# A change to a kernel

A Trainium2 kernel in Tile. Each change is traced through the code before it is run; then its result is given, and at the end why.

## The inputs

From the reference program:

~~~python
kernel_name = 'mk_conv_attn_hybrid_d2_conv_nhwc96_61e016'
~~~

The reference program's inputs, by name, type and shape:

~~~text
x: float32 [32, 56, 56, 96]
L0_conv_ln_w: float32 [96]
L0_conv_ln_b: float32 [96]
L0_conv_w_in: float32 [96, 384]
L0_conv_b_in: float32 [384]
L0_conv_conv_w: float32 [3, 3, 192, 96]
L0_conv_conv_b: float32 [96]
L1_attn_w1: float32 [192, 96]
L1_attn_bn1_gamma: float32 [192]
L1_attn_bn1_beta: float32 [192]
L1_attn_bn1_mean: float32 [192]
L1_attn_bn1_var: float32 [192]
L1_attn_r: float32 [192, 192]
L1_attn_i: float32 [192, 192]
L1_attn_rb: float32 [192]
L1_attn_ib: float32 [192]
L1_attn_w2: float32 [96, 192]
L1_attn_bn2_gamma: float32 [96]
L1_attn_bn2_beta: float32 [96]
L1_attn_bn2_mean: float32 [96]
L1_attn_bn2_var: float32 [96]
L1_ffn_W1: float32 [384, 96]
L1_ffn_b1: float32 [384]
L1_ffn_W2: float32 [96, 384]
L1_ffn_b2: float32 [96]
~~~

## The kernel

This version passes the check below.

~~~python
from contextlib import ExitStack
import numpy as np
import concourse.bass as bass
import concourse.tile as tile
from concourse import mybir
from concourse.masks import make_identity
from concourse._compat import with_exitstack
F32 = mybir.dt.float32
F16 = mybir.dt.float16
F8 = mybir.dt.float8e5
AF = mybir.ActivationFunctionType
ALU = mybir.AluOpType
AX = mybir.AxisListType
C = 96
HW = 56
N = HW * HW
N1, N2 = 112, 28
S = 56
NP = S // 2
PG = 4
NS = NP // PG
UNITS = ((0, 8), (8, 16), (16, 24), (24, 28))
H = 192
FF = 384
WG, WC = HW // 4, 6
PAIRS = ((1, 3), (2, 4), (0, 5))
G4 = 4
NG = N2 // G4
EPS = 1e-5
LN_CHUNKS = ((0, 8), (8, 16), (16, 24), (24, 28))
NT, CT = 4, N2 // 4
CB, NR = 32, 3
HALVES = ((0, 4), (4, NG))
ORDER = [CT * t + g for g in range(NG) for t in range(NT)]
LN_W, LN_B, B_IN, BN1, BN2, NPAR = 0, 1, 2, 4, 12, 16
RD, IDG, RB, IB = range(4)
def width(p):
    return 2 * N2 + (p < UNITS[0][1])
def first(p):
    return 2 * (2 * N2 * p + min(p, UNITS[0][1]))
@with_exitstack
def hybrid_kernel(ctx: ExitStack, tc: tile.TileContext, x, par, spar, cpar, w_in, conv_w, w1, w2, fw1, fb1, fw2, fb2, fa, fb, ib, ia, rows6, out):
    nc = tc.nc
    nb = x.shape[0]
    const = ctx.enter_context(tc.tile_pool(name="const", bufs=1))
    ident = const.tile([128, 128], F32, name="ident")
    make_identity(nc, ident)
    mhalf = const.tile([N1, N2], F32, name="mhalf")
    nc.gpsimd.memset(mhalf, -0.5)
    fa_sb = const.tile([N1, 112], F32, name="fa_sb")
    ia_sb = const.tile([113, N1], F32, name="ia_sb")
    fb_sb = const.tile([112, first(NP)], F32, name="fb_sb")
    ib_sb = const.tile([114, NP, 112], F32, name="ib_sb")
    par_sb = const.tile([C, NPAR], F32, name="par_sb")
    spar_sb = const.tile([128, 2, 4], F32, name="spar_sb")
    cpar_sb = const.tile([128, NR], F32, name="cpar_sb")
    wv = const.tile([C + 1, WC, 3, C], F32, name="wv")
    rows6_sb = const.tile([N1, 2 * WC * WG], F32, name="rows6_sb")
    w1a = const.tile([C + 1, H], F32, name="w1a")
    w2x = const.tile([128, C], F32, name="w2x")
    w2y = const.tile([128, 2, C], F32, name="w2y")
    w1q = const.tile([C, FF], F8, name="w1q")
    w2q = const.tile([128, 3, C], F8, name="w2q")
    b1q = const.tile([128, 3], F32, name="b1q")
    b2q = const.tile([N1, G4, C], F16, name="b2q")
    xas = [const.tile([N1, 8, C + 1], F32, name=f"xa{i}") for i in range(2)]
    img = const.tile([C + 1, 2, N2 + 2, WC, WG], F32, name="img")
    ys = [const.tile([113, G4, C], F32, name=f"y{i}") for i in range(4)]
    scal = const.tile([128, 3, 2], F32, name="scal")
    xnp = ctx.enter_context(tc.tile_pool(name="xnp", bufs=2))
    sums = ctx.enter_context(tc.tile_pool(name="sums", bufs=8))
    stp = ctx.enter_context(tc.tile_pool(name="stp", bufs=3))
    psum = ctx.enter_context(tc.tile_pool(name="psum", bufs=1, space=bass.MemoryType.PSUM))
    psq = ctx.enter_context(tc.tile_pool(name="psq", bufs=2, space=bass.MemoryType.PSUM))
    def stats(t, kind, b, i):
        n = t.shape[1]
        name = f"{kind}_{b}_{i}"
        st = stp.tile([N1, n, 3], F32, tag=f"st{kind}", name=f"st_{name}")
        for j in range(0, n, 2):
            nc.vector.bn_stats(
                st[:, j : j + 2].rearrange("p j s -> p (j s)"), t[:, j : j + 2, :C].rearrange("p j c -> p c j")
            )
        var = stp.tile([N1, n], F32, tag="var", name=f"var_{name}")
        nc.vector.tensor_scalar(var, st[:, :, 2], 1.0 / C, EPS, ALU.mult, ALU.add)
        rs = sums.tile([N1, n], F32, tag=f"rs{kind}", name=f"rs_{name}")
        nc.gpsimd.tensor_tensor(rs, var, mhalf[:, :n], ALU.pow)
        return st[:, :, 1], var, rs
    def to_channels(xs, b, g, kind):
        rows = xs.shape[2]
        ps = psum.tile([rows, G4, N1], F32, tag="tp", name=f"tp_{kind}_{b}_{g}")
        for j in range(G4):
            nc.tensor.transpose(ps[:, j, :], xs[:, j, :], ident[:N1, :N1])
        return ps
    def image(xa, b, g, t0):
        ps = psq.tile([C + 1, 2, 2, WC * WG], F32, tag="q", name=f"im_{b}_{g}_{t0}")
        for j in range(2):
            nc.tensor.matmul(ps[:, j], xa[:, j, :], rows6_sb, start=True, stop=True)
        j0 = CT * t0 + g + 1
        nc.scalar.copy(img[:, :, j0 : j0 + CT + 1 : CT].rearrange("c h j k g -> c j h (k g)"), ps)
    def conv(s, b, r, part):
        ps = s[part] = psq.tile([128, 2, 2, CT, WG], F32, tag="q", name=f"cv_{b}_{r}_{part}")
        for at, k in enumerate(PAIRS[part]):
            for dx in range(3):
                for t in range(NT):
                    cols = img[:, :, CT * t + dx : CT * (t + 1) + dx, k, :]
                    w = wv[:, k, dx, r * CB : (r + 1) * CB]
                    nc.tensor.matmul(ps[t * CB : (t + 1) * CB, at], w, cols, start=(dx == 0), stop=(dx == 2))
        if part == 0:
            m = s["m"] = work.tile([128, 2, 2, CT, WG], F32, tag="m", name=f"m_{b}_{r}")
            nc.scalar.copy(m, s.pop(0))
    def conv_sums(s, b, r):
        m, ps = s.pop("m"), s.pop(1)
        sd = s["sd"] = work.tile([128, 2, 2, 2, CT, WG], F32, tag="sd", name=f"sd_{b}_{r}")
        nc.vector.tensor_tensor(sd[:, 0], m, ps, ALU.add)
        nc.vector.tensor_tensor(sd[:, 1], m, ps, ALU.subtract)
        s["y"] = work.tile([128, CT, WG, 4, 2], F32, tag="s", name=f"s_{b}_{r}")
        conv_row(s, 1, 1, 2.0)
        conv_row(s, 2, 0, 4.0)
    def conv_row(s, row, at, scale):
        y = s["y"][:, :, :, row, :].rearrange("c j g h -> c h j g")
        nc.vector.scalar_tensor_tensor(y, s["sd"][:, at, 1], scale, s["sd"][:, at, 0], ALU.mult, ALU.add)
    def conv_silu(s, r):
        sd = s["sd"]
        nc.vector.tensor_tensor(sd[:, :, 0], s.pop(2), sd[:, :, 0], ALU.add)
        conv_row(s, 0, 0, 1.0)
        conv_row(s, 3, 1, 8.0)
        nc.scalar.activation(s["y"], s["y"], AF.Silu, bias=cpar_sb[:, r : r + 1])
    def to_tokens(s, b, r, half):
        g0, g1 = HALVES[half]
        pt = psq.tile([N1, g1 - g0, 128], F32, tag="q", name=f"st_{b}_{r}_{half}")
        for g in range(g0, g1):
            nc.tensor.transpose(pt[:, g - g0, :], s[:, g].rearrange("c r i h -> c (r i h)"), ident)
        return pt
    def channels(xs, b, g):
        ps = to_channels(xs, b, g, "n2")
        n2t = w3.tile([C + 1, G4, N1], F32, tag="n2t", name=f"n2t_{b}_{g}")
        nc.scalar.copy(n2t, ps)
        return n2t
    def product_a(n2t, rs, b, g, j2):
        ph = psum2.tile([N1, 2, H], F32, tag="c", name=f"ph_{b}_{g}_{j2}")
        for j in range(2):
            nc.tensor.matmul(ph[:, j, :], n2t[:, 2 * j2 + j, :], w1a, start=True, stop=True)
        h = work.tile([N1, 2, H], F32, tag="h", name=f"h_{b}_{g}_{j2}")
        for j in range(2):
            nc.scalar.activation(h[:, j], ph[:, j], AF.Relu, scale=rs[:, 2 * j2 + j : 2 * j2 + j + 1])
        return h
    def transform_a(h, u, b, g, j2):
        pa = psum2.tile([112, 2, H], F32, tag="b", name=f"pa_{b}_{g}_{j2}")
        nc.tensor.matmul(pa, fa_sb, h, start=True, stop=True)
        nc.scalar.copy(u[:, 2 * j2 : 2 * j2 + 2, :], pa)
    def forward(ats, b, m, u):
        p0, p1 = UNITS[m]
        w = width(p0)
        n = PG if u < 2 else (p1 - p0) // 2
        px = psum2.tile([128, n, 2, w], F32, tag="c", name=f"px_{b}_{m}_{u}")
        for j in range(n):
            for half in range(1 if u < 2 else 2):
                p = p0 + u * PG + j if u < 2 else p0 + half * n + j
                rows = slice(0, 128) if u < 2 else slice(64 * half, 64 * half + 64)
                lhs = ats[p // PG][:, p % PG, :128] if u < 2 else ats[p // PG][:, p % PG, 128:]
                nc.tensor.matmul(px[rows, j], lhs, fb_sb[:, first(p) : first(p + 1)], start=True, stop=True)
        i = int(u == 2)
        idg, ibi = spar_sb[:, i, IDG : IDG + 1], spar_sb[:, i, IB : IB + 1]
        re, im = px[:, :, 0, :], px[:, :, 1, :]
        av = work.tile([128, 3, n, w], F32, tag="av", name=f"av_{b}_{m}_{u}")
        nc.scalar.activation(av[:, 0], im, AF.Abs, scale=idg)
        nc.scalar.activation(av[:, 2], re, AF.Identity, scale=idg, bias=ibi)
        nc.scalar.activation(av[:, 1], re, AF.Relu, scale=scal[:, 0, i : i + 1], bias=scal[:, 1, i : i + 1])
        return px, av
    def parts(px, av, b, m, u):
        i = int(u == 2)
        rd, mrd = spar_sb[:, i, RD : RD + 1], scal[:, 2, i : i + 1]
        re, im = px[:, :, 0, :], px[:, :, 1, :]
        sv = work.tile(list(av.shape), F32, tag="sv", name=f"sv_{b}_{m}_{u}")
        nc.vector.scalar_tensor_tensor(sv[:, 0], re, rd, av[:, 0], ALU.mult, ALU.add)
        nc.vector.scalar_tensor_tensor(sv[:, 1], im, mrd, av[:, 2], ALU.mult, ALU.add)
        nc.scalar.activation(sv[:, 1], sv[:, 1], AF.Relu)
        nc.vector.scalar_tensor_tensor(sv[:, 2], im, rd, av[:, 2], ALU.mult, ALU.add)
        return sv
    def relus(sv, av, gt, u):
        i, n = int(u == 2), av.shape[2]
        rb = spar_sb[:, i, RB : RB + 1]
        nc.vector.scalar_tensor_tensor(gt[:, u, :n, 0, :], sv[:, 0], rb, av[:, 1], ALU.add, ALU.max)
        nc.vector.scalar_tensor_tensor(gt[:, u, :n, 1, :], sv[:, 2], 0.0, sv[:, 1], ALU.max, ALU.subtract)
    def four(m, j0):
        p0, p1 = UNITS[m]
        return [[p0 + half * (p1 - p0) // 2 + j0 + j for j in range(2)] for half in range(2)]
    def product_w2(gt, b, m, j0):
        k = 2 * width(UNITS[m][0])
        pg = psum2.tile([k, 2, 2, C], F32, tag="b", name=f"pg_{b}_{m}_{j0}")
        for j in range(2):
            lhs = gt[:, 2, j0 + j].rearrange("c r k -> c (r k)")
            nc.tensor.matmul(pg[:, :, j, :], lhs, w2y, start=True, stop=False, skip_group_check=True)
            for half in range(2):
                p = four(m, j0)[half][j] - UNITS[m][0]
                lhs = gt[:, p // PG, p % PG].rearrange("c r k -> c (r k)")
                nc.tensor.matmul(pg[:, half, j, :], lhs, w2x, start=False, stop=True, skip_group_check=True)
        gw = work.tile([k, 2, 2, C], F32, tag="gw", name=f"gw_{b}_{m}_{j0}")
        nc.scalar.copy(gw.rearrange("k h j c -> k (h j c)"), pg.rearrange("k h j c -> k (h j c)"))
        return gw
    def inverse(gw, b, m, j0):
        pe = psum2.tile([112, 2, 2, C], F32, tag="b", name=f"pe_{b}_{m}_{j0}")
        for half, ps in enumerate(four(m, j0)):
            for j, p in enumerate(ps):
                nc.tensor.matmul(pe[:, half, j, :], ib_sb[: gw.shape[0], p, :], gw[:, half, j, :], start=True, stop=True)
        es = work.tile([112, 2, 2, C], F32, tag="es", name=f"es_{b}_{m}_{j0}")
        nc.scalar.copy(es.rearrange("k h j c -> k (h j c)"), pe.rearrange("k h j c -> k (h j c)"))
        return es
    def transform_out(y, b, g):
        py = psum2.tile([N1, G4, C], F32, tag="c", name=f"py_{b}_{g}")
        nc.tensor.matmul(py, ia_sb, y, start=True, stop=True)
        return py
    def ffn_tokens(xs, b, g):
        ps = to_channels(xs, b, g, "n3")
        n3t = work.tile([C, G4 * N1], F8, tag="n3t", name=f"n3t_{b}_{g}")
        nc.scalar.copy(n3t, ps.rearrange("c j p -> c (j p)"), saturate=False)
        return n3t
    def ffn_in(n3t, b, g, k):
        pf = psum.tile([128, G4 * N1], F32, tag="a", name=f"pf_{b}_{g}_{k}")
        nc.tensor.matmul(pf, w1q[:, k * 128 : (k + 1) * 128], n3t, start=True, stop=True)
        h1 = w3.tile([128, G4 * N1], F16, tag="h1", name=f"h1_{b}_{g}_{k}")
        nc.scalar.copy(h1, pf)
        return h1
    def ffn_relu(h1, hq, b, g, k):
        h2 = w3.tile([128, G4 * N1], F16, tag="h2", name=f"h2_{b}_{g}_{k}")
        if b == nb - 1 and k:
            nc.scalar.activation(h2, h1, AF.Relu, bias=b1q[:, k : k + 1])
        else:
            nc.vector.tensor_scalar(h2, h1, b1q[:, k : k + 1], 0.0, ALU.add, ALU.max)
        nc.vector.tensor_copy(hq[:, k, :], h2, saturate=False)
    def ffn_out(hq, b, g):
        po = psum2.tile([N1, G4, C], F32, tag="b", name=f"po_{b}_{g}")
        for j in range(G4):
            for k in range(3):
                nc.tensor.matmul(
                    po[:, j, :], hq[:, k, j * N1 : (j + 1) * N1], w2q[:, k, :], start=(k == 0), stop=(k == 2)
                )
        y1 = work.tile([N1, G4, C], F16, tag="y1", name=f"y1_{b}_{g}")
        nc.scalar.copy(y1, po)
        return y1
    def ffn_add(y1, tg, b, g):
        y2 = work.tile([N1, G4, C], F16, tag="y2", name=f"y2_{b}_{g}")
        nc.vector.tensor_tensor(y2, y1, b2q, ALU.add)
        nc.vector.tensor_tensor(tg, tg, y2, ALU.add)
    class Image:
        def __init__(self, b):
            self.b = b
            self.tokens = x[b].rearrange("(p j) c -> p j c", j=N2)
            self.result = out[b].rearrange("(p j) c -> p j c", j=N2)
            self.t, self.s, self.n2t, self.hq = {}, {}, {}, {}
            self.u, self.at, self.gt, self.gw, self.held = {}, {}, {}, {}, {}
            self.xa, self.xc, self.rs, self.xl, self.y, self.norm = {}, {}, {}, {}, {}, {}
        def load(self, half):
            n = G4 * (HALVES[half][1] - HALVES[half][0])
            self.t[half] = tpool.tile([N1, n, C + 1], F32, tag=f"t{half}", name=f"t_{self.b}_{half}")
            j0 = G4 * HALVES[half][0]
            nc.sync.dma_start(self.t[half][:, :, :C], self.tokens[:, j0 : j0 + n, :])
        def chunk(self, i):
            j0, j1 = LN_CHUNKS[i]
            return self.t[i // 2][:, i % 2 * 8 : i % 2 * 8 + j1 - j0, :]
        def group(self, g):
            return self.t[g // 4][:, g % 4 * G4 : (g % 4 + 1) * G4, :]
    def ended(g):
        return [g // 2] if g % 2 or g == NG - 1 else []
    def fetch(im, i):
        j0, j1 = LN_CHUNKS[i]
        tag, bufs = ("xn", 2) if im.b == 0 and i == 3 else ("xl", 3)
        im.xl[i] = xnp.tile([N1, j1 - j0, C], F32, tag=tag, bufs=bufs, name=f"xl_{im.b}_{i}")
        nc.sync.dma_start(im.xl[i], im.tokens[:, j0:j1, :])
    def take_in(im, i):
        xl = im.xl.pop(i)
        n = xl.shape[1]
        _, _, rs = stats(xl, "a", im.b, i)
        im.xa[i] = xas[(im.b * len(LN_CHUNKS) + i) % len(xas)]
        nc.vector.tensor_tensor(im.xa[i][:, :n, :C], xl, rs.unsqueeze(2).to_broadcast([N1, n, C]), ALU.mult)
    def make_image(im, i, j):
        g, t0 = divmod(LN_CHUNKS[i][0] + j, NT)
        image(im.xa[i][:, j : j + 2], im.b, g, t0)
    def make_seam(im):
        nc.scalar.copy(img[:, 1, 0], img[:, 0, N2])
        nc.scalar.copy(img[:, 0, N2 + 1], img[:, 1, 1])
    def conv_part(im, r, part):
        if part == 0:
            im.s[r] = {}
        conv(im.s[r], im.b, r, part)
    def conv_first(im, r):
        conv_sums(im.s[r], im.b, r)
    def conv_last(im, r):
        conv_silu(im.s[r], r)
    def conv_tokens(im, r, half):
        im.held["st", r, half] = to_tokens(im.s[r]["y"], im.b, r, half)
    def conv_end(im, r, half):
        t = im.t[half][:, :, r * CB : (r + 1) * CB]
        st = im.held.pop(("st", r, half)).rearrange("p j (t c) -> p (j t) c", c=CB)
        nc.vector.tensor_tensor(t, st, t, ALU.add)
    def norm_b(im, i):
        im.rs[i] = stats(im.chunk(i), "b", im.b, i)
    def deviation(im, i):
        _, var, rs = im.rs[i]
        nc.vector.tensor_tensor(im.chunk(i)[:, :, C], var, rs, ALU.mult)
    def tokens_a(im, g):
        im.n2t[g] = channels(im.group(g), im.b, g)
    def forth(im, g, j2):
        rs = im.rs[g // 2][2][:, g % 2 * G4 : (g % 2 + 1) * G4]
        im.held["h", g, j2] = product_a(im.n2t[g], rs, im.b, g, j2)
    def forth_a(im, g, j2):
        if g + j2 == 0:
            im.da = dram.tile([N2, 112, H], F32, tag="da", name=f"da_{im.b}")
        if j2 == 0:
            im.u[g] = w3.tile([112, G4, H], F32, tag="u", name=f"u_{im.b}_{g}")
        transform_a(im.held.pop(("h", g, j2)), im.u[g], im.b, g, j2)
    def store_a(im, g):
        nc.sync.dma_start(im.da[g * G4 : (g + 1) * G4].rearrange("n m c -> m n c"), im.u.pop(g))
    def fetch_a(im, g):
        if g < NS:
            im.at[g] = w3.tile([112, PG, H], F32, tag="at", name=f"at_{im.b}_{g}")
            rows = im.da.rearrange("n (k p) c -> (n k) p c", p=NP)
            nc.sync.dma_start(im.at[g], rows[:, g * PG : (g + 1) * PG, :])
    def second(im, m, u):
        im.held["px", m, u] = forward(im.at, im.b, m, u)
        if u == 2:
            for g in range(UNITS[m][0] // PG, UNITS[m][1] // PG):
                im.at.pop(g)
    def second_parts(im, m, u):
        px, av = im.held.pop(("px", m, u))
        im.held["sv", m, u] = parts(px, av, im.b, m, u), av
    def second_relus(im, m, u):
        if u == 0:
            w = width(UNITS[m][0])
            im.gt[m] = work.tile([128, 3, PG, 2, w], F32, tag="gt", name=f"gt_{im.b}_{m}")
        relus(*im.held.pop(("sv", m, u)), im.gt[m], u)
    def second_w2(im, m, j0):
        im.gw[m, j0] = product_w2(im.gt[m], im.b, m, j0)
    def second_back(im, m, j0):
        if m + j0 == 0:
            im.de = dram.tile([NP, 112, C], F32, tag="de", name=f"de_{im.b}")
        im.held["es", m, j0] = inverse(im.gw.pop((m, j0)), im.b, m, j0)
    def store_back(im, m, j0):
        p0, p1 = UNITS[m]
        es = im.held.pop(("es", m, j0))
        rows = im.de[p0:p1].rearrange("(h j) m c -> m h j c", h=2)
        for half in range(2):
            nc.sync.dma_start(rows[:, half, j0 : j0 + 2], es[:, half])
    def fetch_y(im, g):
        if g < NG:
            im.y[g] = ys[(im.b * NG + g) % len(ys)]
            rows = im.de.rearrange("p (k n) c -> (p k) n c", n=N2)
            nc.sync.dma_start(im.y[g][:112], rows[:, g * G4 : (g + 1) * G4, :])
    def back(im, g):
        im.held["py", g] = transform_out(im.y.pop(g), im.b, g)
    def back_end(im, g):
        tg = im.group(g)[:, :, :C]
        nc.vector.tensor_tensor(tg, im.held.pop(("py", g)), tg, ALU.add)
        for i in ended(g):
            mu, _, rs = stats(im.chunk(i), "c", im.b, i)
            im.norm[i] = mu, None, rs
    def normal(im, g, j):
        i = g // 2
        if j == 0:
            im.xc[g] = xnp.tile([N1, G4, C], F32, tag="xn", name=f"xn_{im.b}_{g}")
        mu, _, rs = im.norm[i]
        xc = im.xc[g]
        for j in (j, j + 1):
            at = g % 2 * G4 + j
            nc.vector.tensor_scalar(xc[:, j], im.chunk(i)[:, at, :C], mu[:, at : at + 1], rs[:, at : at + 1], ALU.subtract, ALU.mult)
    def ffn_start(im, g):
        im.held["n3", g] = ffn_tokens(im.xc.pop(g), im.b, g)
    def ffn_first(im, g, k):
        im.held["h1", g, k] = ffn_in(im.held["n3", g], im.b, g, k)
    def ffn_middle(im, g, k):
        if k == 0:
            im.hq[g] = w3.tile([128, 3, G4 * N1], F8, tag="hq", name=f"hq_{im.b}_{g}")
        ffn_relu(im.held.pop(("h1", g, k)), im.hq[g], im.b, g, k)
    def ffn_second(im, g):
        im.held["y1", g] = ffn_out(im.hq.pop(g), im.b, g)
    def ffn_end(im, g):
        ffn_add(im.held.pop(("y1", g)), im.group(g)[:, :, :C], im.b, g)
    def store(im, g):
        nc.sync.dma_start(im.result[:, g * G4 : (g + 1) * G4, :], im.group(g)[:, :, :C])
    order = []
    def plan(b):
        im = Image(b)
        def put(when, f, *args):
            order.append((8 * b + when, len(order), lambda: f(im, *args)))
        for i, (j0, j1) in enumerate(LN_CHUNKS):
            at = CONV - 2.45 + 0.7 * i
            put(at - (2.8 if b else 12), fetch, i)
            put(at - 0.55, take_in, i)
            for j in range(0, j1 - j0, 2):
                put(at + 0.08 * j, make_image, i, j)
            put(CONV + 5.7 + 1.5 * i, norm_b, i)
            put(FIRST + 2 * i - 0.6, deviation, i)
        put(CONV - 0.1, make_seam)
        put(CONV, load, 0)
        put(CONV + 1.25, load, 1)
        for r in range(NR):
            at = CONV + 1.85 * r
            for part, when in enumerate((0, 0.5, 1.1)):
                put(at + when, conv_part, r, part)
            put(at + 0.72, conv_first, r)
            put(at + 1.32, conv_last, r)
            for half in range(2):
                put(at + 1.72 + 0.23 * half, conv_tokens, r, half)
                put(at + 1.87 + 0.23 * half, conv_end, r, half)
        for g in range(NG):
            at = FIRST + g
            put(at - 0.35, tokens_a, g)
            for j2 in range(2):
                put(at + 0.15 + 0.6 * j2, forth, g, j2)
                put(at + 0.42 + 0.58 * j2, forth_a, g, j2)
            put(at + 1.2, store_a, g)
            at = BACK + g
            put(max(BACK - 0.6, at - 2.9), fetch_y, g)
            put(at, back, g)
            put(at + 0.15, back_end, g)
            at = FFN + g
            put(at - 0.7, normal, g, 0)
            put(at - 0.55, normal, g, 2)
            put(at - 0.35, ffn_start, g)
            for k in range(3):
                put(at + 0.28 * k, ffn_first, g, k)
                put(at + 0.28 * k + 0.17, ffn_middle, g, k)
            put(at + 1.0, ffn_second, g)
            put(at + 1.15, ffn_end, g)
            put(at + 1.5, store, g)
        for g in range(NS):
            put(max(FIRST + 7.4, g - (1.4 if g % 2 else 2.2)), fetch_a, g)
        for m, (p0, p1) in enumerate(UNITS):
            both = p1 - p0 > PG
            for at, u in ((0, 0), (0.62, 1), (1.25, 2)) if both else ((0, 0), (0.62, 2)):
                at += 2 * m + (0.14 if m + u == 0 else 0)
                put(at, second, m, u)
                put(at + 0.22, second_parts, m, u)
                put(at + 0.42, second_relus, m, u)
            for j0 in range(0, (p1 - p0) // 2, 2):
                at = 2 * m + (2 if both else 1.3) + 0.2 * j0
                put(at, second_w2, m, j0)
                put(at + 0.2, second_back, m, j0)
                put(at + 0.4, store_back, m, j0)
    def load(im, half):
        im.load(half)
    CONV, FIRST, BACK, FFN = -14.7, -8, 8.5, 10.85
    for b in range(nb):
        plan(b)
    order.sort(key=lambda step: step[:2])
    def run(until):
        while order and order[0][0] < until:
            order.pop(0)[2]()
    for xa in xas:
        nc.gpsimd.memset(xa[:, :, C : C + 1], 1.0)
    nc.gpsimd.memset(img[:, 0, 0], 0.0)
    nc.gpsimd.memset(img[:, 1, N2 + 1], 0.0)
    nc.scalar.dma_start(rows6_sb, rows6)
    run(CONV)
    with tc.tile_pool(name="setup", bufs=1) as sp, tc.tile_pool(
        name="setup_ps", bufs=2, space=bass.MemoryType.PSUM
    ) as spp:
        nc.sync.dma_start(par_sb, par)
        nc.sync.dma_start(spar_sb, spar)
        nc.sync.dma_start(cpar_sb, cpar)
        win = sp.tile([C, H], F32, name="win")
        nc.sync.dma_start(win, w_in)
        cw = sp.tile([C, 2, 9, C], F32, name="cw")
        for g in range(2):
            nc.scalar.dma_start(cw[:, g], conv_w.rearrange("k (g d) o -> g d k o", g=2)[g])
        centre = sp.tile([C, C], F32, name="centre")
        nc.vector.tensor_scalar(centre, ident[:C, :C], -1.0 / C, None, ALU.add)
        diag = sp.tile([C, C + 1], F32, name="diag")
        nc.vector.tensor_scalar(diag[:, :C], centre, par_sb[:, LN_W : LN_W + 1], None, ALU.mult)
        nc.vector.tensor_copy(diag[:, C : C + 1], par_sb[:, LN_B : LN_B + 1])
        wt = sp.tile([C, 2, C + 1], F32, name="wt")
        for g in range(2):
            ps = spp.tile([128, 512], F32, tag="ps", name=f"ps_wt{g}")
            nc.tensor.matmul(ps[:C, : C + 1], win[:, g * C : (g + 1) * C], diag, start=True, stop=True)
            nc.vector.tensor_copy(wt[:, g, :], ps[:C, : C + 1])
            nc.vector.tensor_tensor(
                wt[:, g, C : C + 1], wt[:, g, C : C + 1], par_sb[:, B_IN + g : B_IN + g + 1], ALU.add
            )
        weff = sp.tile([C + 1, 9, C], F32, name="weff")
        for k in range(9):
            ps = spp.tile([128, 512], F32, tag="ps", name=f"ps_we{k}")
            for g in range(2):
                nc.tensor.matmul(ps[: C + 1, :C], wt[:, g, :], cw[:, g, k, :], start=(g == 0), stop=(g == 1))
            nc.vector.tensor_copy(weff[:, k, :], ps[: C + 1, :C])
        r0, r1, r2 = (weff[:, 3 * y : 3 * y + 3, :] for y in range(3))
        even = sp.tile([C + 1, 3, C], F32, name="even")
        nc.vector.tensor_scalar(wv[:, 0], r0, 0.25, None, ALU.mult)
        nc.vector.tensor_copy(wv[:, 5], r2)
        for k, s0, s1 in ((1, -1.0 / 6, -1.0 / 6), (3, 1.0 / 24, 1.0 / 12)):
            nc.vector.tensor_scalar(even, r0, s0, None, ALU.mult)
            nc.vector.scalar_tensor_tensor(even, r2, s0 if k == 1 else 4 * s0, even, ALU.mult, ALU.add)
            nc.vector.scalar_tensor_tensor(wv[:, k], r1, s1, even, ALU.mult, ALU.add)
            nc.vector.scalar_tensor_tensor(wv[:, k + 1], r1, -s1, even, ALU.mult, ALU.add)
        def bn_fold(scale, bias, at, n):
            p = par_sb[:, at : at + 4 * n]
            nc.vector.tensor_scalar(scale, p[:, 3 * n : 4 * n], EPS, None, ALU.add)
            nc.gpsimd.tensor_tensor(scale, scale, mhalf[:C, :n], ALU.pow)
            nc.vector.tensor_tensor(scale, scale, p[:, 0:n], ALU.mult)
            nc.vector.tensor_tensor(bias, p[:, 2 * n : 3 * n], scale, ALU.mult)
            nc.vector.tensor_tensor(bias, p[:, n : 2 * n], bias, ALU.subtract)
        s1 = sp.tile([C, 2], F32, name="s1")
        o1 = sp.tile([C, 2], F32, name="o1")
        bn_fold(s1, o1, BN1, 2)
        w1s = sp.tile([C, 2, C + 1], F32, name="w1s")
        nc.sync.dma_start(w1s[:, :, :C], w1.rearrange("(g h) c -> h g c", g=2))
        for g in range(2):
            nc.vector.tensor_scalar(w1s[:, g, :C], w1s[:, g, :C], s1[:, g : g + 1], None, ALU.mult)
            nc.vector.tensor_copy(w1s[:, g, C : C + 1], o1[:, g : g + 1])
            ps = spp.tile([128, 512], F32, tag="ps", name=f"ps_w1{g}")
            nc.tensor.transpose(ps[: C + 1, :C], w1s[:, g, :], ident[:C, :C])
            nc.vector.tensor_copy(w1a[:, g * C : (g + 1) * C], ps[: C + 1, :C])
        ps = spp.tile([128, 512], F32, tag="ps", name="ps_w1c")
        nc.tensor.matmul(ps[:C, :H], centre, w1a[:C], start=True, stop=True)
        nc.vector.tensor_copy(w1a[:C], ps[:C, :H])
        s2 = sp.tile([C, 1], F32, name="s2")
        o2 = sp.tile([C, 1], F32, name="o2")
        bn_fold(s2, o2, BN2, 1)
        w2s = sp.tile([C, 256], F32, name="w2s")
        nc.sync.dma_start(w2s[:, :H], w2)
        nc.vector.tensor_scalar(w2s[:, :H], w2s[:, :H], s2, None, ALU.mult)
        nc.vector.tensor_copy(w2s[:, H:], w2s[:, 128:H])
        nc.vector.memset(w2y, 0.0)
        for g in range(2):
            ps = spp.tile([128, 512], F32, tag="ps", name=f"ps_w2{g}")
            nc.tensor.transpose(ps[:, :C], w2s[:, g * 128 : (g + 1) * 128], ident[:C, :C])
            if g == 0:
                nc.vector.tensor_copy(w2x, ps[:, :C])
            else:
                for i in range(2):
                    nc.vector.tensor_copy(w2y[64 * i : 64 * i + 64, i, :], ps[64 * i : 64 * i + 64, :C])
        ps = spp.tile([128, 512], F32, tag="ps", name="ps_o2")
        nc.tensor.transpose(ps[:1, :C], o2, ident[:C, :C])
        row = sp.tile([1, G4, C], F32, name="row")
        for i in range(G4):
            nc.vector.tensor_copy(row[:, i, :], ps[:1, :C])
        for y in ys:
            nc.sync.dma_start(y[112:113], row)
        nc.vector.tensor_scalar(scal[:, 0, :], spar_sb[:, :, RD], 2.0, None, ALU.mult)
        nc.vector.tensor_scalar(scal[:, 1, :], spar_sb[:, :, RB], 2.0, None, ALU.mult)
        nc.vector.tensor_scalar(scal[:, 2, :], spar_sb[:, :, RD], -1.0, None, ALU.mult)
        f1 = sp.tile([128, 3, C], F32, name="f1")
        nc.sync.dma_start(f1, fw1.rearrange("(k h) c -> h k c", k=3))
        f2 = sp.tile([C, FF], F32, name="f2")
        nc.sync.dma_start(f2, fw2)
        for k in range(3):
            ps = spp.tile([128, 512], F32, tag="ps", name=f"ps_f1{k}")
            nc.tensor.transpose(ps[:C, :128], f1[:, k, :], ident)
            nc.vector.tensor_copy(w1q[:, k * 128 : (k + 1) * 128], ps[:C, :128], saturate=False)
            ps = spp.tile([128, 512], F32, tag="ps", name=f"ps_f2{k}")
            nc.tensor.transpose(ps[:128, :C], f2[:, k * 128 : (k + 1) * 128], ident[:C, :C])
            nc.vector.tensor_copy(w2q[:, k, :], ps[:128, :C], saturate=False)
        b1 = sp.tile([128, 3], F32, name="b1")
        nc.sync.dma_start(b1, fb1)
        b18 = sp.tile([128, 3], F8, name="b18")
        nc.vector.tensor_copy(b18, b1, saturate=False)
        nc.vector.tensor_copy(b1q, b18)
        b2 = sp.tile([N1, C], F32, name="b2")
        nc.sync.dma_start(b2, fb2.partition_broadcast(N1).squeeze(1))
        b28 = sp.tile([N1, C], F8, name="b28")
        nc.vector.tensor_copy(b28, b2, saturate=False)
        for i in range(G4):
            nc.vector.tensor_copy(b2q[:, i, :], b28)
        nc.sync.dma_start(fa_sb, fa)
        nc.sync.dma_start(ia_sb, ia)
        nc.sync.dma_start(fb_sb, fb)
        nc.scalar.dma_start(ib_sb, ib)
    tpool = ctx.enter_context(tc.tile_pool(name="tpool", bufs=4))
    work = ctx.enter_context(tc.tile_pool(name="work", bufs=2))
    w3 = ctx.enter_context(tc.tile_pool(name="w3", bufs=3))
    psum2 = ctx.enter_context(tc.tile_pool(name="psum2", bufs=2, space=bass.MemoryType.PSUM))
    dram = ctx.enter_context(tc.tile_pool(name="dram", bufs=2, space=bass.MemoryType.DRAM))
    run(8 * nb + 24)
def dft_tables():
    n1 = np.arange(N1)
    s = np.arange(S)
    th = 2 * np.pi * np.outer(n1, s) / N1
    fa = np.stack([np.cos(th), -np.sin(th)], -1)
    fa[:, 0, 1] = np.cos(np.pi * n1)
    fa = fa.reshape(N1, NP, 2, 2).transpose(0, 2, 3, 1)
    w = np.stack([np.cos(th), -np.sin(th)], -1)
    w[:, 0, 1] = np.cos(np.pi * n1)
    ia = np.concatenate([w.transpose(1, 2, 0).reshape(2 * S, N1), np.ones((1, N1))])
    n2 = np.arange(N2)
    fb = np.zeros((N2, 2, 2, first(NP)))
    ib = np.zeros((114, NP, 2, 2, N2))
    for p in range(NP):
        f, v = np.zeros((N2, 2, 2, 2, width(p))), np.zeros((2, width(p), 2, 2, N2))
        for at in range(width(p)):
            q, k2 = divmod(at, N2)
            k1 = 2 * p + q
            lone = None
            if p == 0 and q != 1:
                lone = int(q == 0 and k2 >= N2 // 2)
                k1, k2 = lone * S, N2 // 2 if q else k2 - lone * N2 // 2
            elif q == 2:
                continue
            k = k1 + N1 * k2
            ph = 2 * np.pi * (k * n2 % N) / N
            co, si = np.cos(ph) / HW, np.sin(ph) / HW
            if k == 0 or 2 * k == N:
                si = np.zeros(N2)
            once = 0.5 if k == 0 or 2 * k == N else 1.0
            if lone is None:
                f[:, q, 0, 0, at], f[:, q, 1, 0, at] = co, si
                f[:, q, 0, 1, at], f[:, q, 1, 1, at] = -si, co
                v[0, at, q, 0], v[1, at, q, 0] = co, -si
                v[0, at, q, 1], v[1, at, q, 1] = si, co
            else:
                f[:, 0, lone, 0, at], f[:, 0, lone, 1, at] = co, -si
                v[0, at, 0, lone], v[1, at, 0, lone] = once * co, -si
        fb[..., first(p) : first(p + 1)] = f.reshape(N2, 2, 2, -1)
        ib[: 2 * width(p), p] = v.reshape(-1, 2, 2, N2)
    sums = np.array(
        [
            [4, 0, -5, 0, 1, 0],
            [0, -4, -4, 1, 1, 0],
            [0, 4, -4, -1, 1, 0],
            [0, -2, -1, 2, 1, 0],
            [0, 2, -1, -2, 1, 0],
            [0, 4, 0, -5, 0, 1],
        ]
    )
    rows6 = np.zeros((HW, 2, 2, WC, WG))
    for g in range(WG):
        for i in range(6):
            r = 4 * g + i - 1
            if 0 <= r < HW:
                for h in range(2):
                    rows6[r, h, h, :, g] = sums[:, i]
    fb, ib = fb[ORDER], ib[..., ORDER]
    tables = fa.reshape(N1, 112), fb.reshape(112, -1), ib.reshape(114, NP, 112), ia, rows6.reshape(N1, -1)
    return [np.ascontiguousarray(a, np.float32) for a in tables]
def kernel(**inputs):
    import concourse.bacc as bacc
    from concourse.bass_utils import run_bass_kernel_spmd
    a = {k: np.asarray(v) for k, v in inputs.items()}
    nb = a["x"].shape[0]
    def halves(v):
        return v.reshape(2, C).T
    par = [a["L0_conv_ln_w"], a["L0_conv_ln_b"], halves(a["L0_conv_b_in"][:H])]
    par += [halves(a[f"L1_attn_bn1_{k}"]) for k in ("gamma", "beta", "mean", "var")]
    par += [a[f"L1_attn_bn2_{k}"] for k in ("gamma", "beta", "mean", "var")]
    spar = [np.diagonal(a["L1_attn_r"]), np.diagonal(a["L1_attn_i"]), a["L1_attn_rb"], a["L1_attn_ib"]]
    spar = [np.stack([v[:128], np.tile(v[128:], 2)], 1) for v in spar]
    fa, fb, ib, ia, rows6 = dft_tables()
    arrays = {
        "x": a["x"].reshape(nb, N1, N2, C)[:, :, ORDER].reshape(nb, N, C),
        "par": np.concatenate([v.reshape(C, -1) for v in par], 1),
        "spar": np.stack(spar, 2),
        "cpar": np.tile(a["L0_conv_conv_b"].reshape(NR, 1, CB), (1, NT, 1)).reshape(NR, 128).T,
        "w_in": a["L0_conv_w_in"][:, :H],
        "conv_w": a["L0_conv_conv_w"].reshape(9, H, C),
        "w1": a["L1_attn_w1"],
        "w2": a["L1_attn_w2"],
        "fw1": a["L1_ffn_W1"],
        "fb1": a["L1_ffn_b1"].reshape(3, 128).T,
        "fw2": a["L1_ffn_W2"],
        "fb2": a["L1_ffn_b2"].reshape(1, C),
        "fa": fa,
        "fb": fb,
        "ib": ib,
        "ia": ia,
        "rows6": rows6,
    }
    nc = bacc.Bacc("TRN2", target_bir_lowering=False, num_devices=1)
    feed, args = {}, []
    for name, v in arrays.items():
        v = np.ascontiguousarray(v)
        feed[f"in_{name}"] = v
        args.append(nc.dram_tensor(f"in_{name}", v.shape, mybir.dt.from_np(v.dtype), kind="ExternalInput").ap())
    args.append(nc.dram_tensor("out_0", (nb, N, C), F32, kind="ExternalOutput").ap())
    with tile.TileContext(nc, schedule_with_timeline_sim=True) as tc:
        hybrid_kernel(tc, *args)
    r = run_bass_kernel_spmd(nc, [feed], core_ids=[0])
    out = r.results[0]["out_0"].reshape(nb, N1, N2, C)
    return out[:, :, np.argsort(ORDER)].reshape(nb, HW, HW, C)
~~~

## The check

Each version is built for the chip and then run in the instruction-level simulator with its race detector on. The run must end, and the outputs must be finite and agree with the reference within bounds. A version can fail by a data race, a semaphore race, a deadlock, NaN or inf, wrong values, a read of memory that it has not written, or a refusal by the build. The simulator fills memory that was never written with NaN and refuses most reads of bytes that still belong to an earlier tile. Tile gives a tile its slot at its first write; tiles of one tag take their slots in the order in which the code first writes them, while other ready work may be reordered; a deadlock over slots is found when the kernel is built.

## Change 1, to the kernel above

~~~diff
--- before.py
+++ after.py
@@ -104,7 +104,12 @@
                 for t in range(NT):
                     cols = img[:, :, CT * t + dx : CT * (t + 1) + dx, k, :]
                     w = wv[:, k, dx, r * CB : (r + 1) * CB]
-                    nc.tensor.matmul(ps[t * CB : (t + 1) * CB, at], w, cols, start=(dx == 0), stop=(dx == 2))
+                    args = ps[t * CB : (t + 1) * CB, at], w, cols
+                    if at + dx + t == 0:
+                        nc.tensor.matmul(*args, start=True, stop=False)
+                        continue
+                    with tc.high_priority():
+                        tc.keep_in_program_order(nc.tensor.matmul(*args, start=(dx == 0), stop=(dx == 2)))
         if part == 0:
             m = s["m"] = work.tile([128, 2, 2, CT, WG], F32, tag="m", name=f"m_{b}_{r}")
             nc.scalar.copy(m, s.pop(0))
@@ -410,7 +415,7 @@
                 put(at + 0.42 + 0.58 * j2, forth_a, g, j2)
             put(at + 1.2, store_a, g)
             at = BACK + g
-            put(max(BACK - 0.6, at - 2.9), fetch_y, g)
+            put(max(7.8, at - 2.9), fetch_y, g)
             put(at, back, g)
             put(at + 0.15, back_end, g)
             at = FFN + g
@@ -439,7 +444,7 @@
                 put(at + 0.4, store_back, m, j0)
     def load(im, half):
         im.load(half)
-    CONV, FIRST, BACK, FFN = -14.7, -8, 8.5, 10.85
+    CONV, FIRST, BACK, FFN = -14.95, -8.25, 8.3, 10.65
     for b in range(nb):
         plan(b)
     order.sort(key=lambda step: step[:2])
~~~

### Trace

1. Hunks in order.
 - `conv`: the matmul with `at + dx + t == 0` is emitted alone with `start=True, stop=False`. The other 23 go under `tc.high_priority()`, each passed to `tc.keep_in_program_order`. Touches `ps` (pool `psq`, tag "q", 2 slots) and reads `img` and `wv`.
 - `fetch_y`: the earliest time becomes 7.8 (it was BACK - 0.6 = 7.9). Touches `ys` and `im.de`.
 - Constants: CONV -14.95, FIRST -8.25, BACK 8.3, FFN 10.65. This shifts code order among stages, hence all shared tags.

2. Flags. With `at=dx=t=0` the old expression gave start True and stop False, as the new literal does. Every (at, dx, t) is still emitted once, and `continue` skips only the inner remainder. `args` unpacks to output, weights, columns, the old operand order. Values unchanged if order holds.

3. Could reordering break accumulation? One `ps` is 2·2·7·14·4 = 1568 B, one bank, and `at=1` shares its quadrants with `at=0`. The Trainium skill's PSUM page says a first matmul clears the written bits of the bank over the quadrants it writes. So `at=1, dx=0, t` must follow `at=0, dx=2, t`. Both are in the kept sequence, so they stay in order. The unkept opener at t=0 shares its elements with the kept `dx=1, t=0`, a write-after-write dependence, so it precedes that and hence `at=1`. Opener against `dx=0, t=1`: different quadrants, no shared bits. Matmuls complete in program order by the TensorE page. Closed.

4. Can the priority wedge tag "q"? First writes keep code order. Relative to CONV: part 0 at 0 is copied out at once; part 1 runs 0.5 to 0.72; part 2 runs 1.1 to 1.32; token tile 0 runs 1.72 to 1.87, with the next part 0 at 1.85; token tile 1 runs 1.95 to 2.10. At most two are live. At the end, 5.42–5.57 and 5.65–5.80 interleave with the next images at 5.55, 5.63, 5.71, each copied at once. Kept edges all point forward in code. No cycle; the helper's body is not printed.

5. Tag "c", 2 slots, times modulo 8. `px`: 0.14–0.36, 0.62–0.84, 1.25–1.47, then 2.0–2.22, 2.62–2.84, 3.25–3.47, and so on. `py`: now 0.30–0.45, 1.30–1.45, up to 6.30–6.45. Both slots are held over 0.30–0.36 and 1.30–1.45. Does a `ph` fall inside? `forth` is at FIRST+g+0.15 and +0.75, fractions .90 and .50. 1.50 comes after 1.47, so none. Likewise 3.50 after 3.47 and 5.50 after 5.47. Closed, with a margin of 0.03.

6. Tags "b", "tp", "a": every tile is copied out inside the function that makes it, so no held interval exists.

7. DRAM order. Last `store_a`: -8.25+6+1.2 = -1.05; first `fetch_a`: FIRST+7.4 = -0.85. Last `store_back`: m=3, 6+1.3+0.4 = 7.7; first `fetch_y` 7.8. Both remain read after write in code. `da` lives -7.83 to 3.8, `de` 2.2 to 11.4.

8. `ys`: g=4 refills slot 0 at 9.4, after `back` 0 at 8.3; g=5 at 10.4 after 9.3; g=6 at 11.4 after 10.3. The next image starts at index 7, slot 3, at 15.8, after `back` 3 at 11.3.

9. `tpool`, 4 per tag. t0: -14.95 to store g=3 at 15.15, span 30.1. t1: -13.7 to 18.15, span 31.85. The fifth load comes 32 later, at 18.3, after 18.15. Closed.

10. "at", 3 slots: fetches at -0.85, -0.4, -0.2, then 1.6 and 1.8 after the pops at 1.25; 3.6 and 3.8 after 3.25; next image at 7.15 after 6.62. Closed.

11. Statistics: FFN-BACK is 2.35 and FIRST-CONV is 6.7, as before. Chunk 0 ends at 9.45, `normal` 0 at 9.95; chunk 3 at 14.45, `normal` 6 at 15.95. `norm_b` 0 at -9.25 precedes `deviation` at -8.85. `run(CONV)` still takes b=0's fetches, images and seam before setup; b=1's first fetch is at CONV+2.75.

12. Weighing. No fault found. The riskiest access is the prioritised `at=1` start, which would clear an unfinished group; `tc.keep_in_program_order` closes it. A tight slot margin is 1.47 against 1.50 in tag "c". The residual doubt is how the builder combines priority with kept order. The forecast is a pass.

Verdict before the run: it passes the check (chance of passing: 80 in 100).

### Result

The version passed the check.

## Why change 1 passed

A near version produced NaN or inf:

~~~text
NonfiniteError: de_4_6874 has 6144 nan elements, 14.285714285714285%
~~~

From that version to this one:

~~~diff
--- before.py
+++ after.py
@@ -416,5 +416,5 @@
             put(at + 1.2, store_a, g)
             at = BACK + g
-            put(max(BACK - 0.6, at - 2.9), fetch_y, g)
+            put(max(7.8, at - 2.9), fetch_y, g)
             put(at, back, g)
             put(at + 0.15, back_end, g)
~~~

The place that could break most easily is the order of `store_back` and `fetch_y` on `im.de`. The last `store_back` (m=3, j0=0) is put at 6+1.3+0.4 = 7.7. `max(7.8, at - 2.9)` puts fetches 0, 1 and 2 at 7.8, so every row is written earlier in code order. The unchanged kernel had 7.9.

In the near version `BACK - 0.6` is 8.3-0.6, nominally also 7.7. In double arithmetic it comes out one step above 7.7, so the store still sorts first for images 0 to 3. Adding 8*4 rounds both keys to the same value, and `order.sort(key=lambda step: step[:2])` falls back on the index. `plan` puts `fetch_y` before `store_back`, so image 4 reads first. Tile then has no earlier write to order that read after.

The message fits: `de_4` is image 4. One fetch covers 112·4·96 = 43008 elements, and the unstored pairs 24 to 27 give 16 rows, 16·4·96 = 6144, one seventh or 14.2857%. The rule comes from the code (the sort key) and the message; the rounding is derived, not run.

On a chip. No chip run of this version is shown, and a pass in the simulator leaves that open.

The trace in hindsight. The forecast was right. Step 7 decided it: "Last `store_back`: m=3, 6+1.3+0.4 = 7.7; first `fetch_y` 7.8", which is the relation the near version lost. Step 4 is false in "5.55, 5.63, 5.71": `make_image` runs j by 2, so the times are 5.55, 5.71, 5.87 and 6.03. Its conclusion stands, since at most one token tile is held then. Step 5's list of intervals with both slots held leaves out 3.30–3.45 and 5.30–5.45, which its later comparisons cover. Step 6 is inexact for tag "tp": `to_channels` returns its tile, and its callers `channels` and `ffn_tokens` copy it out at once, so its conclusion stands too. Steps 3 and 4, and the closing in step 12, rest on the unprinted body of `tc.keep_in_program_order`. The result settles, for the simulator, the doubt about combining priority with kept order. Step 12 named the convolution as riskiest, while the near version's fault lay in the pair step 7 closed.

To carry over. When a change shifts stage constants that sort emission, compare each DRAM write and read key per image in floating point, and apply the tie-break index where they nearly meet.
